# A change to a kernel

A Trainium2 kernel in raw Bass. Each change is traced through the code before it is run; then its result is given, and at the end why.

## The inputs

From the reference program:

~~~python
kernel_name = 'mk_seq_postln_d4_jaxref_r8_20bae8'
~~~

The reference program's inputs, by name, type and shape:

~~~text
L0_attn_x: float32 [4, 512, 128]
L0_attn_Wq: float32 [1024, 128]
L0_attn_Wk: float32 [1024, 128]
L0_attn_Wv: float32 [1024, 128]
L0_attn_Wa: float32 [1024, 128]
L0_attn_ba: float32 [1024]
L0_attn_Wb: float32 [16, 128]
L0_attn_bb: float32 [16]
L0_attn_Wg: float32 [1024, 128]
L0_attn_Wo: float32 [128, 1024]
L0_attn_qcw: float32 [1024, 1, 4]
L0_attn_qcb: float32 [1024]
L0_attn_kcw: float32 [1024, 1, 4]
L0_attn_kcb: float32 [1024]
L0_attn_vcw: float32 [1024, 1, 4]
L0_attn_vcb: float32 [1024]
L0_attn_ln_w: float32 [64]
L0_attn_ln_b: float32 [64]
L0_ffn_w1_w: float32 [512, 128]
L0_ffn_w1_s: float32 [512]
L0_ffn_w2_w: float32 [512, 128]
L0_ffn_w2_s: float32 [512]
L0_ffn_h1_w: float32 [512, 512]
L0_ffn_h1_s: float32 [512]
L0_ffn_h2_w: float32 [512, 512]
L0_ffn_h2_s: float32 [512]
L0_ffn_w3_w: float32 [128, 512]
L0_ffn_w3_s: float32 [128]
L1_attn_Wq: float32 [128, 128]
L1_attn_bq: float32 [128]
L1_attn_Wk: float32 [128, 128]
L1_attn_bk: float32 [128]
L1_attn_Wv: float32 [128, 128]
L1_attn_bv: float32 [128]
L1_attn_Wo: float32 [128, 128]
L1_attn_bo: float32 [128]
L1_attn_Wpk: float32 [128, 128]
L1_attn_bpk: float32 [128]
L1_attn_Wpq: float32 [128, 128]
L1_attn_bpq: float32 [128]
L1_attn_rel_emb: float32 [128, 128]
L1_ffn_t_emb: float32 [4, 128]
L1_ffn_sw1: float32 [128, 256]
L1_ffn_sb1: float32 [256]
L1_ffn_sw3: float32 [128, 256]
L1_ffn_sb3: float32 [256]
L1_ffn_sw2: float32 [256, 128]
L1_ffn_sb2: float32 [128]
L1_ffn_w1: float32 [8, 128, 128]
L1_ffn_b1: float32 [8, 128]
L1_ffn_w2: float32 [8, 128, 128]
L1_ffn_b2: float32 [8, 128]
L2_attn_time_maa_x: float32 [1, 1, 128]
L2_attn_time_maa_w: float32 [1, 1, 128]
L2_attn_time_maa_k: float32 [1, 1, 128]
L2_attn_time_maa_v: float32 [1, 1, 128]
L2_attn_time_maa_r: float32 [1, 1, 128]
L2_attn_time_maa_w1: float32 [128, 128]
L2_attn_time_maa_w2: float32 [4, 32, 128]
L2_attn_time_decay: float32 [1, 1, 128]
L2_attn_time_decay_w1: float32 [128, 64]
L2_attn_time_decay_w2: float32 [64, 128]
L2_attn_time_faaaa: float32 [8, 16]
L2_attn_W_r: float32 [128, 128]
L2_attn_W_k: float32 [128, 128]
L2_attn_W_v: float32 [128, 128]
L2_attn_W_o: float32 [128, 128]
L2_attn_ln_g: float32 [128]
L2_attn_ln_b: float32 [128]
L2_ffn_W: float32 [128, 128]
L2_ffn_b: float32 [128]
L2_ffn_V_r: float32 [128, 32]
L2_ffn_C: float32 [128, 32]
L3_attn_wq: float32 [128, 128]
L3_attn_wk: float32 [128, 128]
L3_attn_wv: float32 [128, 128]
L3_ffn_Ws1: float32 [128, 512]
L3_ffn_bs1: float32 [512]
L3_ffn_Ws2: float32 [256, 128]
L3_ffn_bs2: float32 [128]
L3_ffn_We1: float32 [12, 128, 768]
L3_ffn_be1: float32 [12, 768]
L3_ffn_We2: float32 [12, 384, 128]
L3_ffn_be2: float32 [12, 128]
L3_ffn_Wr: float32 [128, 12]
L3_ffn_br: float32 [12]
~~~

## The kernel

This version passes the check below. Parts that the changes do not touch are left out, as marked.

~~~python
import itertools
from contextlib import ExitStack
import numpy as np
import concourse.bass as bass
from concourse import mybir
F32 = mybir.dt.float32
BF16 = mybir.dt.bfloat16
ALU = mybir.AluOpType
ACT = mybir.ActivationFunctionType
AXX = mybir.AxisListType.X
P = 128
B, T = 4, 512
# ... lines 13 to 52 left out
def layernorm(c, loads):
# ... lines 54 to 60 left out
    with ExitStack() as ctx:
# ... lines 62 to 91 left out
        def _(eng):
            for b in range(B):
                eng.wait_ge(mean, base + b + 1)
                eng.tensor_tensor(D[:, b, :], c.R[:, b, :], c.ps[:, b, :], ALU.subtract).then_inc(centred, 1)
# ... lines 96 to 135 left out
def ternary_ffn(c):
# ... lines 137 to 157 left out
    SPAN, ROW = 64, 256
    c.bands = [[c.nc.dram_tensor(f"da_bands{i}{j}", (UNITS * P * ROW,), F32, kind="Internal").ap() for j in range(2)] for i in range(2)]
    with ExitStack() as ctx:
# ... lines 161 to 184 left out
        def _(eng):
# ... lines 186 to 199 left out
            def last(b):
                eng.wait_ge(act_done, acts["gelu", b, 1, HT - 1])
                for k in range(HT):
                    mm = eng.matmul(c.ps[:, 4, :], w3[:, k, :], H3[:, k, :], start=k == 0, stop=k == HT - 1)
                mm.then_inc(tiles, 1)
            eng.wait_ge(loaded, 16 * len(pairs))
            for b in range(B):
                for m in ORDER:
                    if m == 3 and b:
                        last(b - 1)
# ... lines 210 to 214 left out
            last(B - 1)
# ... lines 216 to 371 left out
def routed_ffn(c):
# ... lines 373 to 386 left out
    with ExitStack() as ctx:
# ... lines 388 to 454 left out
        def _(eng):
            eng.wait_ge(s["scattered"], 16 * 2 * NT)
            for i, (first, last) in enumerate(FETCH):
                if i:
                    eng.wait_ge(s["fetched"], 16 * i)
                eng.dma_start(XS[:, first:last, :], slots[first * P:last * P, :].rearrange("(j p) x -> p j x", p=P)).then_inc(s["fetched"], 16)
# ... lines 461 to 612 left out
        def _(eng):
# ... lines 614 to 635 left out
            eng.tensor_tensor(part[:, 0, :], top[:, 1, :], top[:, 0, :], ALU.subtract).then_inc(s["gap"], 1)
# ... lines 637 to 646 left out
            step(eng.tensor_tensor(begins[:, :], ends[:, :], count[:, :], ALU.subtract))
            step(eng.tensor_tensor(upto[:, :, :], upto[:, :, :], each[:, :, :], ALU.subtract))
# ... lines 649 to 723 left out
def rwkv_attention(c):
# ... lines 725 to 732 left out
    with ExitStack() as ctx:
# ... lines 734 to 949 left out
        def _(eng):
            def x(b):
                return c.X[:, b, PAD:PAD + T]
            def shift(b):
                eng.tensor_tensor(xx[:, :], c.X[:, b, PAD - 1:PAD + T - 1], x(b), ALU.subtract).then_inc(chain, 1)
# ... lines 955 to 985 left out
            def centre(b):
                eng.wait_ge(ym, b + 1)
                eng.wait_ge(yo, 2 * b + 1)
                eng.tensor_tensor(centred[:, :], Y[:, :], TAIL, ALU.subtract).then_inc(yc, 1)
# ... lines 990 to 1059 left out
UNITS = QT * QUAD
def rotary_attention(c):
    d = c.dram
    NITER = B * GROUPS
    SIDES, PARTS, ROWS = 2, 3, 64
# ... lines 1065 to 1070 left out
    names = ("loaded", "projected", "multiplied", "pooled", "cast", "split", "written", "packed0", "packed1", "packed2", "scores",
             "maxima", "turned", "kept", "parted", "shifts", "tscores", "exps", "mixed", "tokens", "values",
# ... lines 1073 to 1079 left out
    with ExitStack() as ctx:
# ... lines 1081 to 1084 left out
        F = c.sb("ra_F", [P, SIDES, T], ctx)
        split = bf16("ra_split", [P, SIDES, PARTS, T], ctx)
# ... lines 1087 to 1132 left out
        def _(eng):
            def write_queries(b):
                eng.wait_ge(s["split"], b * SIDES + 1)
                for part, first, times in REPEATED:
                    eng.dma_start(parts[b % 2][0, first:first + times].rearrange("i p t -> p i t"),
                                  split[:, 0, part, :].unsqueeze(1).to_broadcast([P, times, T])).then_inc(s["written"], 16)
            def write_keys(b):
                eng.wait_ge(s["split"], b * SIDES + 2)
                for first, count in CYCLED:
                    eng.dma_start(parts[b % 2][1, first:first + count].rearrange("i p t -> p i t"),
                                  split[:, 1, 0:count, :]).then_inc(s["written"], 16)
# ... lines 1144 to 1179 left out
        def _(eng):
            def project(b, i):
                if b >= 2:
                    eng.wait_ge(s["multiplied"], b * NPROJ + i)
                eng.matmul(ps[:, project_bank(b, i), :], W[:, i, :], c.X[:, b, PAD:PAD + T], start=True, stop=True).then_inc(s["projected"], 1)
# ... lines 1185 to 1223 left out
            def transposed(V):
# ... lines 1225 to 1228 left out
                if V >= 3:
                    eng.wait_ge(s["exps"], V - 2)
                eng.matmul(ps[:, tscore_bank(V), :], KS[0:DEPTH, g, h, k * P:(k + 1) * P], QS[0:DEPTH, g, h, :],
                           start=True, stop=True).then_inc(s["tscores"], 1)
            def mix(m, k):
# ... lines 1234 to 1238 left out
                eng.wait_ge(s["exps"], UNITS * m + QUAD * k + QUAD)
# ... lines 1240 to 1295 left out
        def _(eng):
            def high(b, j):
                eng.wait_ge(s["pooled"], 2 * (b * SIDES + j) + 1)
                if b:
                    eng.wait_ge(s["written"], 16 * WRITES * b)
                eng.activation(split[:, j, 0, :], F[:, j, :], ACT.Copy).then_inc(s["cast"], 1)
            def middle(b, j):
                eng.wait_ge(s["pooled"], 2 * (b * SIDES + j) + 2)
                eng.activation(split[:, j, 1, :], F[:, j, :], ACT.Copy).then_inc(s["cast"], 1)
# ... lines 1305 to 1320 left out
            def exponential(m, v):
# ... lines 1322 to 1325 left out
                eng.activation(PT[:, k % 2, h, :], ps[:, tscore_bank(UNITS * m + v), :], ACT.Exp).then_inc(s["exps"], 1)
# ... lines 1327 to 1355 left out
        def _(eng):
            def total(b, j):
                eng.wait_ge(s["multiplied"], b * NPROJ + 2 * j + 2)
                eng.wait_ge(s["split"], (b - 1) * SIDES + SIDES)
                eng.tensor_tensor(F[:, j, :], tmp[:, 2 * j, :], tmp[:, 2 * j + 1, :], ALU.add).then_inc(s["pooled"], 1)
            def rest(b, j):
                eng.wait_ge(s["cast"], 2 * (b * SIDES + j) + 1)
                eng.tensor_tensor(F[:, j, :], F[:, j, :], split[:, j, 0, :], ALU.subtract).then_inc(s["pooled"], 1)
            def last(b, j):
                eng.wait_ge(s["cast"], 2 * (b * SIDES + j) + 2)
                eng.tensor_tensor(split[:, j, 2, :], F[:, j, :], split[:, j, 1, :], ALU.subtract).then_inc(s["split"], 1)
            def part(m):
                eng.wait_ge(s["kept"], m + 1)
                eng.tensor_tensor(shift[:, :], shift[:, :], shifts[:, 0, :], ALU.subtract).then_inc(s["parting"], 1)
# ... lines 1370 to 1372 left out
                eng.tensor_tensor(shifts[:, 2, :], shift[:, :], shifts[:, 1, :], ALU.subtract).then_inc(s["parted"], 1)
            for j in range(SIDES):
                total(1, j)
                rest(1, j)
                last(1, j)
            part(0)
            for m in range(NITER):
# ... lines 1380 to 1388 left out
                if g == 3 and b + 2 < B:
                    last(b + 2, 0)
                    total(b + 2, 1)
                if g == 0 and b and b + 1 < B:
                    last(b + 1, 1)
        @block.vector
        def _(eng):
            def multiply(b, i):
                if b >= 1:
                    eng.wait_ge(s["pooled"], 2 * ((b - 1) * SIDES + i // 2) + 1)
                eng.wait_ge(s["projected"], b * NPROJ + i + 1)
                eng.tensor_tensor(tmp[:, i, :], rope[:, i, :], ps[:, project_bank(b, i), :], ALU.mult).then_inc(s["multiplied"], 1)
            def first_total(j):
                eng.wait_ge(s["multiplied"], 2 * j + 2)
                eng.tensor_tensor(F[:, j, :], tmp[:, 2 * j, :], tmp[:, 2 * j + 1, :], ALU.add).then_inc(s["pooled"], 1)
            def first_rest(j):
                eng.wait_ge(s["cast"], 2 * j + 1)
                eng.tensor_tensor(F[:, j, :], F[:, j, :], split[:, j, 0, :], ALU.subtract).then_inc(s["pooled"], 1)
            def first_last(j):
                eng.wait_ge(s["cast"], 2 * j + 2)
                eng.tensor_tensor(split[:, j, 2, :], F[:, j, :], split[:, j, 1, :], ALU.subtract).then_inc(s["split"], 1)
            def maximum(m, u):
                if u == 0 and m >= 2:
                    eng.wait_ge(s["turned"], m - 1)
                eng.wait_ge(s["scores"], UNITS * m + u + 1)
                eng.tensor_reduce(top[:, m % 2, u:u + 1], ps[:, score_bank(UNITS * m + u), :], AXX, ALU.max, negate=True).then_inc(s["maxima"], 1)
            def invert(b, bank, i, pieces):
                cols = slice(i * T // pieces, (i + 1) * T // pieces)
                eng.wait_ge(s["placed"], 2 * b + 1)
                eng.reciprocal(ratio[:, cols], ps[:, bank, cols]).then_inc(s["divided"], 1)
            def divide(b, bank, pieces):
                eng.wait_ge(s["placed"], 2 * b + 2)
                eng.wait_ge(s["divided"], divided(b) + pieces)
                eng.tensor_tensor(ratio[:, :], ps[:, bank, :], ratio[:, :], ALU.mult).then_inc(s["divided"], 1)
            def finish(b, pieces):
                eng.wait_ge(s["divided"], divided(b) + pieces + 1)
                eng.tensor_tensor(c.R[:, b, :], c.X[:, b, PAD:PAD + T], ratio[:, :], ALU.add)
            eng.wait_ge(s["roped"], 32)
            multiply(0, 0)
            multiply(0, 1)
            first_total(0)
            multiply(0, 2)
            first_rest(0)
            multiply(0, 3)
            first_last(0)
            first_total(1)
            multiply(1, 0)
            first_rest(1)
            multiply(1, 1)
            first_last(1)
            multiply(1, 2)
            multiply(1, 3)
            for m in range(LEAD):
                for u in range(UNITS):
                    maximum(m, u)
            for m in range(NITER):
                b, g = m // GROUPS, m % GROUPS
                for v in range(UNITS):
                    if m + LEAD < NITER:
                        maximum(m + LEAD, v)
                    if g == 0 and b and v in (8, 10, 12, 14):
                        invert(b - 1, SIDE_BANK, (v - 8) // 2, PIECES)
                    if g == 1 and b and v == 8:
                        divide(b - 1, SIDE_BANK, PIECES)
                    if g == 1 and b and v == 10:
                        finish(b - 1, PIECES)
                    if g >= 2 and b + 2 < B and v in (8, 12):
                        multiply(b + 2, 2 * (g - 2) + (v == 12))
            invert(B - 1, 0, 0, 1)
            divide(B - 1, 1, 1)
            finish(B - 1, 1)
def relative_attention(c):
    d, nc = c.dram, c.nc
    SPAN, BAND = 64, 192
    ROW = SPAN + BAND
    WIDE = 3 * SPAN + P
    NITER = B * GROUPS
    TOTAL = NITER * UNITS
    LAST = NITER * QT
    AHEAD, BEHIND, STAGES, RING = 5, 2, 3, 6
    LEAD = AHEAD * QUAD
    PARTS, BLOCKS, ROWS, FIXED, UPPER = 3, 8, 64, 96, 67
    QUERIES, KEYS = range(2)
    SIDES = 2
    CHOSEN, SELECTED, JUMPED = 6, 11, 13
    TABLED = JUMPED + 4 + 4
    CLEARED, BLANKED = 8, 2
    QUERIES_SPLIT, KEYS_SPLIT = 4, 3
    CASTS, POOLED, SIDED, PROJECTED = 5, 7, 3, 4
# ... lines 1478 to 1484 stand in the diff
    PK, PQ = 2, 3
    parts = [nc.dram_tensor(f"da_parts{i}", (SIDES, GROUPS, BLOCKS * QUAD * DH, T), BF16, kind="Internal").ap() for i in range(2)]
    steps = [nc.dram_tensor(f"da_steps{i}", (2 * HEADS, PARTS, T), BF16, kind="Internal").ap() for i in range(2)]
    table_parts = nc.dram_tensor("da_table_parts", (2, BLOCKS, P, BAND), BF16, kind="Internal").ap()
    fixed_parts = nc.dram_tensor("da_fixed_parts", (HEADS, PARTS, BAND), BF16, kind="Internal").ap()
    def skewed(buf, t, half):
        first = (t * QUAD * P + half * 64) * ROW + SPAN
        return bass.AP(buf.tensor, buf.offset + first, [[ROW - 1, 64], [P * ROW, QUAD], [1, BAND]])
    def bf16(name, shape, ctx):
        return ctx.enter_context(nc.sbuf_tensor(name, shape, BF16))
    with ExitStack() as ctx:
        W = c.sb("da_W", [P, 3, P], ctx)
        place = c.sb("da_place", [P, GROUPS, P], ctx)
        bias = c.sb("da_bias", [P, 4], ctx)
        bv = c.sb("da_bv", [P, P], ctx)
        bo = c.sb("da_bo", [P, 1], ctx)
        heads = c.sb("da_heads", [P, HEADS], ctx)
        PT = c.sb("da_PT", [P, 2, QUAD, T], ctx)
        early = PT[:, :, :, :].rearrange("p s h t -> p (s h t)")
        rel = early[:, 0:256].rearrange("p (k x) -> p k x", k=2)
        Wp = early[:, 256:512].rearrange("p (k x) -> p k x", k=2)
        pairs = [(Wp, d["da_Wp"]), (rel, d["da_rel"]), (bias[:, :], d["da_bias"]), (W[:, :, :], d["da_W"]), (heads[:, :], d["da_heads"]),
                 (bv[:, :], d["da_bv"]), (bo[:, :], d["da_bo"]), (place[:, :, :], d["da_place"])]
        AT = bf16("da_AT", [P, HEADS, BAND], ctx)
        Q = bf16("da_Q", [P, 2, GROUPS, QUAD, T], ctx)
        K = bf16("da_K", [P, GROUPS, QUAD, T], ctx)
        QL, QU = Q[:, 0, :, :, :], Q[:, 1, :, :, :]
        packed_ones = 1.0019378662109375
        def operand(tile, first, last):
            return tile[first:last, :, :, :].rearrange("p g h t -> p (g h t)")
        def clear(eng, rows, value):
            eng.memset(rows.bitcast(F32), value).then_inc(s["cleared"], 1)
        def half_ones(eng, half):
            clear(eng, QL[FIXED:P, half * GROUPS // 2:(half + 1) * GROUPS // 2, :, :].rearrange("p g h t -> p (g h t)"), packed_ones)
        def relative_pool_blanks(eng):
            clear(eng, operand(K, ROWS, FIXED), packed_ones)
            clear(eng, operand(K, FIXED, P), 0.0)
            half_ones(eng, 0)
            eng.wait_ge(s["cleared"], 3)
            clear(eng, AT[ROWS:, :, :].rearrange("p h x -> p (h x)"), 0.0)
            eng.wait_ge(s["cleared"], 4)
            half_ones(eng, 1)
        ends = c.sb("da_ends", [P, 1], ctx)
        chosen = c.sb("da_chosen", [P, HEADS], ctx)
        raised = c.sb("da_raised", [P, 2, 2, HEADS], ctx)
        jump = c.sb("da_jump", [2 * HEADS, 1], ctx)
        ps = c.ps
        pkq = early[:, 512:768].rearrange("p (k x) -> p k x", k=2)
        tables = early[:, 768:1152].rearrange("p (k x) -> p k x", k=2)
        fixed = early[0:HEADS, 2048:2240]
        A_table, B_table = tables[:, 0, :], tables[:, 1, :]
        count = [0]
        def relative_tensor_tables(eng):
            eng.wait_ge(s["loaded"], 16 * len(pairs))
            eng.matmul(ps[:, 1, 0:P], Wp[:, 0, :], rel[:, 0, :], start=True, stop=True)
            eng.matmul(ps[:, 1, P:2 * P], Wp[:, 1, :], rel[:, 1, :], start=True, stop=True).then_inc(s["projected"], 1)
            for _ in range(4):
                eng.matmul(ps[:, 3, :], c.ones_mean[:, :], c.R[:, 0, :], start=True, stop=True)
            eng.wait_ge(s["tables"], CHOSEN)
            eng.matmul(ps[0:HEADS, 2, 0:BAND], chosen[:, :], tables[:, 0, :], start=True, stop=True).then_inc(s["projected"], 1)
            for _ in range(4):
                eng.matmul(ps[:, 3, :], c.ones_mean[:, :], c.R[:, 0, :], start=True, stop=True)
        def relative_vector_tables(eng, b):
            def table(ins):
                count[0] += 1
                ins.then_inc(s["tables"], 1)
            def settled():
                eng.wait_ge(s["tables"], count[0])
            pk, pq = pkq[:, 0, :], pkq[:, 1, :]
            pk_low, pk_up, pq_low, pq_up = pk[:, 0:1], pk[:, P - 1:P], pq[:, P - 1:P], pq[:, 0:1]
            if b == 0:
                table(eng.memset(raised[:, :, :, :], 0.0))
                table(eng.memset(jump[:, :], 0.0))
                eng.wait_ge(s["loaded"], 16 * len(pairs))
                eng.wait_ge(s["projected"], 1)
                table(eng.tensor_tensor(pkq[:, :, :], ps[:, 1, 0:2 * P].rearrange("p (k x) -> p k x", k=2),
                                        bias[:, PK:PQ + 1].unsqueeze(2).to_broadcast([P, 2, P]), ALU.add))
                settled()
            elif b == 1:
                table(eng.tensor_scalar(chosen[:, :], heads[:, :], pq_low, -scale, ALU.mult, ALU.mult))
                table(eng.tensor_scalar(A_table[:, 0:P], pk, pk_low, None, ALU.subtract))
                table(eng.tensor_scalar(A_table[:, P:], pk_up.to_broadcast([P, BAND - P]), pk_low, None, ALU.subtract))
                assert count[0] == CHOSEN, count
                table(eng.tensor_tensor(ends[:, 0:1], bias[:, Wq:Wq + 1], pq_low, ALU.add))
            elif b == 2:
                table(eng.tensor_scalar(B_table[:, 0:SPAN + 1], pq_up.to_broadcast([P, SPAN + 1]), pq_low, scale, ALU.subtract, ALU.mult))
                table(eng.tensor_scalar(B_table[:, SPAN + 1:], pq[:, 0:P - 1], pq_low, scale, ALU.subtract, ALU.mult))
# ... lines 1572 to 1575 left out
        F = c.sb("da_F", [P, SIDES, T], ctx)
        split = bf16("da_split", [P, SIDES, PARTS, T], ctx)
# ... lines 1578 to 1586 left out
        wide = c.sb("da_wide", [P, UNITS, 32], ctx)
# ... lines 1588 to 1608 left out
        def projections(b, i):
            return TABLE_PRODUCTS + PROJECTED * b + i
# ... lines 1611 to 1629 left out
        def wide_tile(t):
            return wide[:, t * QUAD:(t + 1) * QUAD, :].rearrange("p h c -> p (h c)")
        def copied(eng, U):
            eng.wait_ge(s["probs_s" if U % 2 else "probs_v"], U // 2 + 1)
        @block.sync
        def _(eng):
# ... lines 1636 to 1638 left out
            def write_queries(m):
                b, g = m // GROUPS, m % GROUPS
                eng.wait_ge(s["pooled"], POOLED * b + QUERIES_SPLIT)
                buf, at = group(m, QUERIES)
                rows = slice(g * QUAD * DH, (g + 1) * QUAD * DH)
                for part, first, times in REPEATED:
                    dst = bass.AP(buf, at + first * BLOCK, [[T, QUAD * DH], [BLOCK, times], [1, T]])
                    eng.dma_start(dst, split[rows, QUERIES, part, :].unsqueeze(1).to_broadcast([QUAD * DH, times, T])).then_inc(s["written"], 16)
                if g == 0:
                    eng.wait_ge(s["pooled"], POOLED * (b + 1))
                    eng.dma_start(steps[b % 2], step_split[:, :, :]).then_inc(s["written"], 16)
            def write_keys(m):
                b, g = m // GROUPS, m % GROUPS
                eng.wait_ge(s["pooled"], POOLED * b + KEYS_SPLIT)
                buf, at = group(m, KEYS)
                rows = slice(g * QUAD * DH, (g + 1) * QUAD * DH)
                for first, count in CYCLED:
                    dst = bass.AP(buf, at + first * BLOCK, [[T, QUAD * DH], [BLOCK, count], [1, T]])
                    eng.dma_start(dst, split[rows, KEYS, 0:count, :]).then_inc(s["written"], 16)
            def pack(m):
# ... lines 1659 to 1663 left out
                for tile, side in ((K, KEYS), (QL, QUERIES)):
# ... lines 1665 to 1681 left out
            def write_bands(j):
                M, t = j // QT, j % QT
                eng.wait_ge(s["ab_copied"], (j + 1) * QUAD)
# ... lines 1685 to 1705 left out
            eng.wait_ge(s["emptied"], 1)
# ... lines 1707 to 1735 left out
        def _(eng):
            def prepared(b, i, w):
                bank = ps[:, prepared_bank(b, i), :]
                eng.matmul(bank, W[:, w, :], c.X[:, b, PAD:PAD + T], start=True, stop=True).then_inc(s["projected"], 1)
            def steps_up(b):
# ... lines 1741 to 1744 left out
                for side in (QUERIES, KEYS):
                    mm = eng.matmul(bank, raised[:, side, :, :].rearrange("p k h -> p (k h)"), F[:, side, :],
                                    start=side == QUERIES, stop=side == KEYS)
                mm.then_inc(s["projected"], 1)
            def tokens(b):
# ... lines 1750 to 1752 left out
                mm.then_inc(s["projected"], 1)
            def band(v):
# ... lines 1755 to 1759 left out
                if v >= 2:
                    eng.wait_ge(s["ab_copied"], v - 1 if v < LEAD else v)
# ... lines 1762 to 1764 left out
            def score(U):
# ... lines 1766 to 1768 left out
                first, edge, last = t * P, (t + 1) * P, (t + 1) * P + SPAN
                at, at_lo, at_hi = slice(first, edge), slice(first, first + 64), slice(first + 64, edge)
                if u == 0:
                    eng.wait_ge(s["wide"], doubled(m))
# ... lines 1773 to 1775 left out
                if U >= 3:
                    eng.wait_ge(s["exps"], U - 2)
                eng.matmul(bank[:, 0:edge], QL[:, g, h, at], K[:, g, h, 0:edge], start=True, stop=False)
                if t < QT - 1:
                    eng.matmul(bank[:, last:], QU[:, g, h, at], K[:, g, h, last:], start=False, stop=False)
                    eng.matmul(lo[:, edge:last], QU[:, g, h, at_lo], K[:, g, h, edge:last], start=False, stop=False)
                    eng.matmul(hi[:, edge:last], QL[:, g, h, at_hi], K[:, g, h, edge:last], start=False, stop=False)
# ... lines 1783 to 1786 left out
            def turn(U):
                eng.wait_ge(s["exps"], U + 1)
# ... lines 1789 to 1793 left out
            def mix(S, blocks):
                m, t = S // QT, S % QT
                b, g = m // GROUPS, m % GROUPS
                if blocks[0] == 0:
                    if t == 0:
                        eng.wait_ge(s["sided"], SIDED * (b + 1))
                        if m:
                            eng.wait_ge(s["normed"], m)
# ... lines 1802 to 1810 left out
            def invert(m):
                eng.wait_ge(s["wide"], widened(m))
                if m:
                    eng.wait_ge(s["added_up"], m + 1)
# ... lines 1815 to 1819 left out
            def put(m):
                eng.wait_ge(s["normed"], m + 1)
# ... lines 1822 to 1828 left out
            eng.wait_ge(s["emptied"], 1)
            for v in range(LEAD):
                band(v)
            eng.wait_ge(s["blanked"], BLANKED)
            score(0)
            score(1)
            for m in range(NITER + 1):
                b, g = m // GROUPS, m % GROUPS
                for u in range(UNITS):
# ... lines 1838 to 1853 left out
                    if g == 0 and b + 1 < B and m < NITER:
                        if u == 11:
                            if m:
                                eng.wait_ge(s["added_up"], m + 1)
# ... lines 1858 to 1863 left out
                    if g == 1 and b + 1 < B and u == 0:
                        eng.wait_ge(s["cast"], CASTS * (b + 1) + 3)
                        tokens(b + 1)
        @block.scalar
        def _(eng):
            def pack_tables():
# ... lines 1870 to 1879 left out
                eng.wait_ge(s["emptied"], 1)
# ... lines 1881 to 1884 left out
            def high(b, j):
# ... lines 1886 to 1888 left out
                eng.activation(split[:, j, 0, :], F[:, j, :], ACT.Copy).then_inc(s["cast"], 1)
            def keep_steps(b):
                eng.wait_ge(s["projected"], projections(b, 3))
                src = ps[0:2 * HEADS, prepared_bank(b, 2), :]
                if b == 0:
                    eng.wait_ge(s["tables"], JUMPED)
                eng.activation(step, src, ACT.Identity, bias=jump[:, 0:1])
                eng.activation(step_split[:, 0, :], src, ACT.Identity, bias=jump[:, 0:1]).then_inc(s["cast"], 1)
            def middle(b, j, after):
                eng.wait_ge(s["pooled"], POOLED * b + after)
                eng.activation(split[:, j, 1, :], F[:, j, :], ACT.Copy).then_inc(s["cast"], 1)
            def band(v):
                j, h = v // QUAD, v % QUAD
                if h == 0 and j >= STAGES:
                    eng.wait_ge(s[f"wrote{j % STAGES}"], 32 * (j // STAGES))
                eng.wait_ge(s["ab"], v + 1)
                eng.activation(AB[:, j % STAGES, h, :, :], ps[:, band_bank(v), 0:2 * BAND].rearrange("p (k x) -> p k x", k=2), ACT.Copy)\
                   .then_inc(s["ab_copied"], 1)
            def exponential(U):
                m, u = U // UNITS, U % UNITS
                eng.wait_ge(s["maxima"], 2 * U + 2)
                if U >= 2:
                    eng.wait_ge(s["probs_t"], U - 1)
                if u == 0 and m >= 2:
                    eng.wait_ge(s["inverted"], m - 1)
                eng.activation(E[:, U % 2, :], ps[:, score_bank(U), :], ACT.Exp, bias=top[:, u:u + 1],
                               accum_out=total[:, m % 2, u:u + 1]).then_inc(s["exps"], 1)
            def copy(U):
                S, h = U // QUAD, U % QUAD
                eng.wait_ge(s["probs_t"], U + 1)
                if S >= 2:
                    eng.wait_ge(s["mixed"], S - 1)
                eng.activation(PT[:, S % 2, h, :], ps[:, 2 + U % 2, :], ACT.Copy).then_inc(s["probs_s"], 1)
            def keep(m):
                eng.wait_ge(s["wide_t"], m + 1)
                if m:
                    eng.wait_ge(s["normed"], m)
                eng.activation(IT[:, :], ps[:, SIDE_BANK, :], ACT.Copy).then_inc(s["wide_c"], 1)
            for j in range(SIDES):
                high(0, j)
            keep_steps(0)
            middle(0, KEYS, 1)
            middle(0, QUERIES, 2)
            pack_tables()
            blank = c.X[:, 0, PAD + T:PAD + T + SPAN].unsqueeze(1).to_broadcast([P, RING * QUAD, SPAN])
            units = across[:, 0:RING * QUAD * WIDE].rearrange("p (u x) -> p u x", x=WIDE)
            eng.activation(units[:, :, 0:SPAN], blank, ACT.Copy)
            eng.activation(across[:, RING * QUAD * WIDE:], c.X[:, 0, PAD + T:PAD + T + SPAN], ACT.Copy)
            for half in range(2):
                corner = units[64 - 64 * half:128 - 64 * half, :, SPAN + (P + SPAN) * half:2 * SPAN + (P + SPAN) * half]
                eng.activation(corner, blank[64 - 64 * half:128 - 64 * half, :, :], ACT.Copy)\
                   .then_inc(s["blanked"], 1)
            for v in range(LEAD):
                band(v)
            for m in range(NITER + 1):
                b, g = m // GROUPS, m % GROUPS
                for u in range(UNITS):
                    U = m * UNITS + u
                    if m < NITER:
                        exponential(U)
                        if U + LEAD < TOTAL:
                            band(U + LEAD)
                    if U and U % 2 == 0 and U <= TOTAL:
                        copy(U - 1)
                    if m and u == 3:
                        keep(m - 1)
                    if g == 0 and b + 1 < B and m < NITER:
                        if u in (13, 14):
                            high(b + 1, u - 13)
                        if u == 15:
                            keep_steps(b + 1)
                    if g == 1 and b + 1 < B and u < 2:
                        middle(b + 1, KEYS if u == 0 else QUERIES, u + 1)
        @block.gpsimd
        def _(eng):
            def less(b, j, cast):
                eng.wait_ge(s["cast"], CASTS * b + cast)
                eng.tensor_tensor(F[:, j, :], F[:, j, :], split[:, j, 0, :], ALU.subtract).then_inc(s["pooled"], 1)
            def last(b, j, cast):
                eng.wait_ge(s["cast"], CASTS * b + cast)
                eng.tensor_tensor(split[:, j, 2, :], F[:, j, :], split[:, j, 1, :], ALU.subtract).then_inc(s["pooled"], 1)
# ... lines 1970 to 1979 stand in the diff
                eng.tensor_copy(step_split[:, 1, :], step).then_inc(s["pooled"], 1)
                eng.wait_ge(s["pooled"], POOLED * b + 6)
                eng.tensor_tensor(step_split[:, 2, :], step, step_split[:, 1, :], ALU.subtract).then_inc(s["pooled"], 1)
            def double(m):
                g = m % GROUPS
                eng.wait_ge(s[f"packed{m % 2}"], 16 * PACKS * (m // 2 + 1))
                eng.tensor_copy(QU[0:ROWS, g, :, :].rearrange("p h t -> p (h t)").bitcast(F32),
                                QL[0:ROWS, g, :, :].rearrange("p h t -> p (h t)").bitcast(F32)).then_inc(s["wide"], 1)
            prepare(0)
            complete(0)
            for m in range(3):
                double(m)
            for m in range(NITER):
                b, g = m // GROUPS, m % GROUPS
                if g == 0 and b + 1 < B:
                    prepare(b + 1)
                    complete(b + 1)
                if m + 3 < NITER:
                    double(m + 3)
                eng.wait_ge(s["inverted"], m + 1)
                if m:
                    eng.wait_ge(s["wide_t"], m)
                eng.tensor_copy(wide[:, :, :], inverse[:, :].unsqueeze(2).to_broadcast([P, UNITS, 32])).then_inc(s["wide"], 1)
        @block.vector
        def _(eng):
            def table(ins):
                count[0] += 1
                ins.then_inc(s["tables"], 1)
            def settled():
                eng.wait_ge(s["tables"], count[0])
            def queries(b):
                eng.wait_ge(s["projected"], projections(b, 1))
                if b:
                    eng.wait_ge(s["pooled"], POOLED * b)
                eng.tensor_scalar(F[:, QUERIES, :], ps[:, prepared_bank(b, 0), :], ends[:, 0:1], scale, ALU.add, ALU.mult).then_inc(s["sided"], 1)
            def keys(b):
                eng.wait_ge(s["projected"], projections(b, 2))
                eng.tensor_scalar(F[:, KEYS, :], ps[:, prepared_bank(b, 1), :], bias[:, Wk:Wk + 1], None, ALU.add).then_inc(s["sided"], 1)
            def values(b):
                eng.wait_ge(s["projected"], projections(b, 4))
                if b >= 2:
                    eng.wait_ge(s["mixed"], QT * GROUPS * (b - 1))
                eng.tensor_tensor(V[:, b % 2, :, 0:P], ps[:, prepared_bank(b, 3), :].rearrange("p (k x) -> p k x", k=QT),
                                  bv[:, :].unsqueeze(1).to_broadcast([P, QT, P]), ALU.add).then_inc(s["sided"], 1)
            def three(fp32, split):
                table(eng.tensor_copy(split(0), fp32))
                settled()
                table(eng.tensor_tensor(fp32, fp32, split(0), ALU.subtract))
                settled()
                table(eng.tensor_copy(split(1), fp32))
                settled()
                table(eng.tensor_tensor(split(2), fp32, split(1), ALU.subtract))
            def maximum(U):
                m, u, b, g, t, h = where(U)
                bank = ps[:, score_bank(U), :]
                first, last = max(t * P - SPAN, 0), min(t * P + P + SPAN, T)
                skip = first - (t * P - SPAN)
                eng.wait_ge(s["scores"], U + 1)
                eng.tensor_tensor(bank[:, first:last], bank[:, first:last], window[:, slot(U), skip:skip + last - first],
                                  ALU.add).then_inc(s["maxima"], 1)
                eng.wait_ge(s["maxima"], 2 * U + 1)
                eng.tensor_reduce(top[:, u:u + 1], bank, AXX, ALU.max, negate=True).then_inc(s["maxima"], 1)
            def copy(U):
                S, h = U // QUAD, U % QUAD
                eng.wait_ge(s["probs_t"], U + 1)
                if S >= 2:
                    eng.wait_ge(s["mixed"], S - 1)
                eng.tensor_copy(PT[:, S % 2, h, :], ps[:, 2 + U % 2, :]).then_inc(s["probs_v"], 1)
            def invert(m):
                eng.wait_ge(s["exps"], (m + 1) * UNITS)
                if m:
                    eng.wait_ge(s["wide"], widened(m - 1))
                eng.reciprocal(inverse[:, :], total[:, m % 2, :]).then_inc(s["inverted"], 1)
            def norm(m):
                eng.wait_ge(s["wide_c"], m + 1)
                eng.wait_ge(s["mixed"], (m + 1) * QT)
                if m:
                    eng.wait_ge(s["placed"], m)
                eng.tensor_tensor(ON[:, :], ps[:, MIX_BANK, :], IT[:, :], ALU.mult).then_inc(s["normed"], 1)
            def add(m):
                b = m // GROUPS
                eng.wait_ge(s["placed"], m + 1)
                eng.tensor_tensor(c.R[:, b, :], c.R[:, b, :], ps[:, SIDE_BANK, :], ALU.add).then_inc(s["added_up"], 1)
            table(eng.tensor_scalar(raised[:, QUERIES, 0, :], heads[:, :], A_table[:, P:P + 1], None, ALU.mult))
            table(eng.tensor_scalar(raised[:, KEYS, 1, :], heads[:, :], B_table[:, 0:1], None, ALU.mult))
            assert count[0] == SELECTED, count
            eng.wait_ge(s["projected"], TABLE_PRODUCTS)
            table(eng.tensor_copy(fixed[:, :], ps[0:HEADS, 2, 0:BAND]))
            settled()
            table(eng.tensor_copy(jump[0:HEADS, :], fixed[:, P:P + 1]))
            assert count[0] == JUMPED, count
            queries(0)
# ... lines 2072 to 2078 stand in the diff
            eng.memset(V[:, :, :, P:], 0.0).then_inc(s["cleared"], 1)
            values(0)
            eng.wait_ge(s["pooled"], POOLED)
            eng.memset(window[64:128, :, 0:SPAN], 0.0)
            eng.memset(window[0:64, :, SPAN + P:], 0.0)
            eng.tensor_scalar(c.R[:, :, :], c.X[:, :, PAD:PAD + T], bo[:, 0:1], None, ALU.add).then_inc(s["added_up"], 1)
            eng.wait_ge(s["added_up"], 1)
            for m in range(NITER + 1):
                b, g = m // GROUPS, m % GROUPS
                for u in range(UNITS):
                    U = m * UNITS + u
                    if m < NITER:
                        maximum(U)
                    if U >= 2 and U % 2 == 0 and U <= TOTAL:
                        copy(U - 2)
                    if m and u == 0:
                        invert(m - 1)
                    if m and u == 6:
                        norm(m - 1)
                    if m and u == 10:
                        add(m - 1)
                    if g == 0 and b + 1 < B and m < NITER:
                        if u == 12:
                            queries(b + 1)
                        if u == 13:
                            keys(b + 1)
                    if g == 1 and b + 1 < B and u == 1:
                        values(b + 1)
def delta_attention(c):
    d = c.dram
    M = 8
    CP = 32
    NC = T // CP
    CH = 16
    SB = 8
    NP = B * M
    DK = 64
    XC = 2 * CH
    TAPS = PAD + 1
    I = 32
    GR, GP = 4, NP // 4
    UPDATES = (6, 7, 0, 1)
    TURNED = ((2, 3), (4, 4))
    ACROSS = (2, 3)
    LAST_KEYS = range(1, NP // 2, 2)
    BEGUN = 7
    REPEATS = 5
    GC = 2 * SB * CP + SB
    names = ("loaded", "staged_k", "staged_q", "staged_v", "prepared", "beta_ps", "beta", "proj", "evac", "kq", "g", "gt", "kt", "ktc",
             "chain", "y", "w", "t", "wc", "upd", "decayed", "state", "o", "centred", "gate_ps",
             "gate", "var", "log", "scaled", "normed", "wo", "wo_copied", "transposed", "prefix", "prep", "whole",
             "abc", "begun", "halves", "laid")
    s = {n: c.nc.alloc_semaphore(name="dl_" + n) for n in names}
    with ExitStack() as ctx:
        taps = [c.sb(f"dl_taps_{n}", [P, TAPS, M * P], ctx) for n in "kqv"]
        Wa = c.sb("dl_Wa", [P, M * P], ctx)
        Wg = c.sb("dl_Wg", [P, M * P], ctx)
        Wo = c.sb("dl_Wo", [P, M, P], ctx)
        Wb = c.sb("dl_Wb", [P, B, P], ctx)
        vec = c.sb("dl_vec", [P, 4 * M + 3], ctx)
        sums = c.sb("dl_sums", [P, 2, P], ctx)
        parity = c.sb("dl_parity", [P, 2 + GR], ctx)
        beta = c.sb("dl_beta", [P, T + CP], ctx)
        nbeta = c.sb("dl_nbeta", [P, T + CP], ctx)
        kc = c.sb("dl_kc", [P, 2, NP, CH], ctx)
        kkN = c.sb("dl_kkN", [P, NP, 2, CP], ctx)
        kqN = c.sb("dl_kqN", [P, NP, CP, 2], ctx)
        vN = c.sb("dl_vN", [P, CP, NP], ctx)
        aN = c.sb("dl_aN", [P, CP, NP], ctx)
        KT = c.sb("dl_KT", [P, 2, 2, GR, P], ctx)
        WT = c.sb("dl_WT", [P, GR, P], ctx)
        ST = c.sb("dl_ST", [P, NP, DK], ctx)
        Abc = c.sb("dl_Abc", [P, 2, 2, NP, I], ctx)
        GX = c.sb("dl_GX", [P, 2, 2 * GR, GR, XC // 2], ctx)
        Gflat = c.sb("dl_G", [P, GC * 4], ctx)
        G = Gflat[:, 0:2 * CP * CP].rearrange("p (x t) -> p x t", t=CP)
        own = Gflat[:, :].rearrange("p (b y) -> p b y", y=GC)[:, :, 0:2 * SB * CP].rearrange("p b (t s) -> p b t s", s=2 * CP)[:, :, :, 0:SB]
        aT = c.sb("dl_aT", [P, 2, I, 2, SB + 1], ctx)
        first_one = c.sb("dl_first_one", [P, I, 2, SB + 1], ctx)
        F = c.sb("dl_F", [P, 2, I, 2, SB + 1], ctx)
# ... lines 2159 to 2227 left out
        def _(eng):
            def project(m, first, last, fresh):
                for i in range(first, last):
# ... lines 2231 to 2243 left out
            def products_of_keys(m):
                eng.wait_ge(s["kq"], m + 1)
                eng.wait_ge(s["evac"], (m + 1) * PROJ)
                eng.sem_inc(c.past, 1)
# ... lines 2248 to 2266 left out
            def middle(n, e):
                j = 2 * n + e
                eng.wait_ge(s["w"], 2 * j + 1)
                eng.sem_inc(c.past, 1)
# ... lines 2271 to 2274 left out
                eng.sem_inc(c.past, 1)
                for swap in range(2):
                    if swap:
                        eng.wait_ge(s["y"], 6 * j + 5)
                        eng.sem_inc(c.past, 1)
# ... lines 2280 to 2300 left out
            def boundary(n, e):
                j4 = 8 * n + 4 * e
                def next_start(r):
                    eng.wait_ge(s["state"], j4 + max(r + 1, 2 * e))
                    eng.sem_inc(c.past, 1)
                    start(1 - e, r)
                def update(g, k, h, r):
                    rows, cols = slice(32 * r, 32 * r + 32), slice(DK * h, DK * h + DK)
                    at = (2 * g + k) * DK
                    last = (g, k, h) == (GR - 1, 1, 1)
                    mm = eng.matmul(ps[cols, UPDATES[r], at:at + DK], KT[rows, e, k, g, cols],
                                    WT[rows, g, DK * (h ^ k):DK * (h ^ k) + DK], start=False, stop=(g, k) == (GR - 1, 1))
                    if last:
                        mm.then_inc(s["upd"], 1)
                eng.wait_ge(s["w"], 4 * n + 2 * e + 2)
                eng.sem_inc(c.past, 1)
# ... lines 2317 to 2323 left out
                eng.sem_inc(c.past, 1)
# ... lines 2325 to 2330 left out
                if e == 1:
                    eng.wait_ge(s["gt"], 2 * n + 3)
                    eng.sem_inc(c.past, 1)
                    later_products(n + 1)
            def centre(n):
                eng.wait_ge(s["o"], 2 * n + 2)
                eng.sem_inc(c.past, 1)
# ... lines 2338 to 2351 left out
            def out(n):
                eng.wait_ge(s["normed"], n + 1)
                eng.sem_inc(c.past, 1)
# ... lines 2355 to 2412 left out
            eng.sem_inc(c.past, 1)
            later_products(0)
            eng.sem_inc(s["y"], GR)
# ... lines 2416 to 2423 left out
        def _(eng):
            scale = float(DK) ** -0.5
            def evacuate(m, first, last):
                for i in range(first, last):
# ... lines 2428 to 2507 left out
            def scale_decays(m, e):
# ... lines 2509 to 2511 left out
                for t in range(CH):
                    ins = eng.activation(FB[:, e, :, t // SB, t % SB], F[:, e, :, t // SB, t % SB], ACT.Copy, scale=beta_now[:, 1, t:t + 1])
                ins.then_inc(s["prep"], 1)
            def halves(n):
                eng.wait_ge(s["transposed"], 6 * n + 6)
                eng.activation(half[:, :, :], F[:, :, :, 0, SB], ACT.Copy).then_inc(s["halves"], 1)
# ... lines 2518 to 2566 left out
        def _(eng):
# ... lines 2568 to 2585 left out
            def accumulate(m, e):
                at = 2 * m + e + 1
                flat = "p i u t -> p (i u t)"
                eng.tensor_tensor_scan(F[:, e, :, :, :].rearrange(flat), aT[:, e, :, :, :].rearrange(flat), first_one[:, :, :, :].rearrange(flat),
                                       0.0, ALU.mult, ALU.add).then_inc(s["transposed"], 1)
                eng.wait_ge(s["transposed"], 3 * at - (0 if e or m == 0 else 1))
                eng.tensor_tensor(whole[:, e, :], F[:, e, :, 0, SB], F[:, e, :, 1, SB], ALU.mult).then_inc(s["prefix"], 1)
# ... lines 2593 to 2595 left out
            def prepare_first(e):
# ... lines 2597 to 2604 left out
                eng.tensor_tensor(FB[:, e, :, :, :], F[:, e, :, :, 0:SB],
                                  half_of(nbeta, 0, e).rearrange("p (u t) -> p u t", t=SB).unsqueeze(1).to_broadcast([P, I, 2, SB]), ALU.mult)\
                   .then_inc(s["prep"], 1)
            def inputs(j, e, u, at):
# ... lines 2609 to 2611 left out
                eng.tensor_tensor(queries, Y[:, times, :][:, 1::2, :].rearrange("p t i -> p i t"), F[:, e, :, u, 1:], ALU.mult)
# ... lines 2613 to 2627 left out
            def middle(n, e):
# ... lines 2629 to 2633 left out
                eng.tensor_tensor(ahead, ahead, F[:, e, :, 1, SB].unsqueeze(2).to_broadcast([P, I, SB]), ALU.mult).then_inc(s["begun"], 1)
# ... lines 2635 to 2696 left out
            def norm(n):
# ... lines 2698 to 2701 left out
                eng.scalar_tensor_tensor(Q[:, :].rearrange("p (m x) -> p x m", m=M), D[:, :].rearrange(by_row, m=M), vec[:, LB:LB + 1],
                                         gate[:, :, :].rearrange("p t n -> p (t n)").rearrange(by_row, m=M), ALU.add, ALU.mult)\
                   .then_inc(s["normed"], 1)
# ... lines 2705 to 2885 left out
~~~

## The check

Each version is built for the chip and then run in the instruction-level simulator with its race detector on. The run must end, and the outputs must be finite and agree with the reference within bounds. A version can fail by a data race, a semaphore race, a deadlock, NaN or inf, wrong values, a read of memory that it has not written, or a refusal by the build. The simulator fills memory that was never written with NaN and refuses most reads of bytes that still belong to an earlier tile. The race detector takes semaphore waits and drains, with what follows from them, as order. Queue order serves between TensorE's matmuls and transposes, except in the row-tile case below; on another engine it does not order a compute instruction's write after an earlier compute instruction's read, whatever the distance. It also counts as data races, when nothing orders them, two engines on one PSUM bank and 32-partition quadrant, reads included; two matmuls from different row tiles of one tiling mode into one bank and quadrant; and two Pool instructions in which different Q7 cores both read or both write the same 16 partitions, the cores being counted from each operand's start partition. A wait on an engine's compute instruction covers its earlier compute instructions. Most reads of SBUF or PSUM bytes last written under another tensor's name are refused, padding included.

## Change 1, to the kernel above

~~~diff
--- before.py
+++ after.py
@@ -1478,7 +1478,7 @@
     TABLE_PRODUCTS = 2
     names = ("loaded", "written", "packed0", "packed1", "wrote0", "wrote1", "wrote2", "windows0", "windows1", "projected", "ab", "cleared",
              "scores", "probs_t", "mixed", "wide_t", "placed", "tables", "sided", "maxima", "probs_v", "inverted",
-             "normed", "added_up", "cast", "ab_copied", "exps", "probs_s", "wide_c", "pooled", "wide", "blanked", "emptied")
+             "normed", "added_up", "cast", "ab_copied", "exps", "probs_s", "wide_c", "pooled", "wide", "blanked", "emptied", "halved")
     s = {n: c.sem("da_" + n) for n in names}
     scale = (DH * 3) ** -0.5
     Wq, Wk, Wv = range(3)
@@ -1970,10 +1970,20 @@
             def prepare(b):
                 eng.wait_ge(s["projected"], projections(b, 3))
                 less(b, KEYS, 2)
-                less(b, QUERIES, 2)
+                if b:
+                    less(b, QUERIES, 2)
+                else:
+                    eng.wait_ge(s["pooled"], 1)
+                    eng.wait_ge(s["halved"], 1)
+                    eng.sem_inc(s["pooled"], 1)
             def complete(b):
                 last(b, KEYS, 4)
-                last(b, QUERIES, 5)
+                if b:
+                    last(b, QUERIES, 5)
+                else:
+                    eng.wait_ge(s["pooled"], 3)
+                    eng.wait_ge(s["halved"], 2)
+                    eng.sem_inc(s["pooled"], 1)
                 eng.wait_ge(s["cast"], CASTS * b + 3)
                 eng.tensor_tensor(step, step, step_split[:, 0, :], ALU.subtract).then_inc(s["pooled"], 1)
                 eng.wait_ge(s["pooled"], POOLED * b + 5)
@@ -2072,7 +2082,12 @@
             keys(0)
             three(tables[:, :, :], lambda i: table_split[:, :, i, :])
             settled()
+            eng.wait_ge(s["projected"], projections(0, 3))
+            eng.wait_ge(s["cast"], 1)
+            eng.tensor_tensor(F[:, QUERIES, :], F[:, QUERIES, :], split[:, QUERIES, 0, :], ALU.subtract).then_inc(s["halved"], 1)
             three(fixed[:, :], lambda i: fixed_split[:, i, :])
+            eng.wait_ge(s["cast"], CASTS)
+            eng.tensor_tensor(split[:, QUERIES, 2, :], F[:, QUERIES, :], split[:, QUERIES, 1, :], ALU.subtract).then_inc(s["halved"], 1)
             assert count[0] == TABLED, count
             clear(eng, BT[ROWS:, :, :].rearrange("p h x -> p (h x)"), 0.0)
             eng.memset(operand(QU, ROWS, P).bitcast(F32), 0.0).then_inc(s["emptied"], 1)
~~~

### Trace

1. The diff, hunk by hunk.
- Hunk 1 adds the semaphore name "halved" to `names` in `relative_attention`.
- Hunk 2 (GpSimd, `prepare` and `complete`): for b = 0, `less(0, QUERIES, 2)` becomes waits on `pooled >= 1` and `halved >= 1` and a `sem_inc(s["pooled"], 1)`. `last(0, QUERIES, 5)` becomes waits on `pooled >= 3` and `halved >= 2` and another `sem_inc`.
- Hunk 3 (VectorE): after the first `three` and `settled()`, waits on `projected >= projections(0, 3)` and `cast >= 1`, then `F[:, QUERIES] -= split[:, QUERIES, 0]` (halved 1). After the second `three`, a wait on `cast >= CASTS`, then a write of `split[:, QUERIES, 2]` (halved 2). No PSUM bank is touched.

2. Counts for b = 0. `QUERIES, KEYS = range(2)` gives 0 and 1. ScalarE increments `cast` in this order: high(0,0) 1, high(0,1) 2, keep_steps 3, middle(KEYS) 4, middle(QUERIES) 5, matching `CASTS` = 5. GpSimd increments `pooled`: less KEYS 1, `sem_inc` 2, last KEYS 3, `sem_inc` 4, step subtract 5, copy 6, subtract 7, matching `POOLED` = 7. `KEYS_SPLIT` = 3 and `QUERIES_SPLIT` = 4 keep their meaning. For b = 1 and b = 3 `if b:` takes the old lines, with `pooled` running 8 to 14 and 22 to 28. The totals are unchanged.

3. Can a `sem_inc` overtake an engine increment of `pooled`? The Trainium skill, page "PSUM — Partial Sum Buffer", states that a sequencer instruction waits only for earlier instructions to be dispatched, not completed. A bare `sem_inc` could therefore land before less KEYS finishes. The line `eng.wait_ge(s["pooled"], 1)` stands before it, and only less KEYS can supply that 1. The increment to 3 comes from `last(0, KEYS, 4)`, which waits `cast >= 4` and is issued after the `sem_inc`. The second `sem_inc` stands behind `eng.wait_ge(s["pooled"], 3)`. The increment to 5 comes from an instruction issued after it. Each value 1 to 5 has one possible producer.

4. First new subtract: earlier accesses to its operands. It reads `split[:, QUERIES, 0]`, written by high(0,0), which also reads `F[:, QUERIES]`. `cast >= 1` is exactly that instruction's completion. TensorE's `steps_up(0)` reads `F[:, side, :]` too. `projections(0, 3)` = 2 + 0 + 3 = 5, the count `keep_steps` awaits before reading that product, so the matmul read is finished before the overwrite. The earlier write of `F[:, QUERIES]` by `queries(0)` is on the same engine; `settled()` waits on a later VectorE instruction, which covers it. The removed `less` waited `cast >= 2`, needed only for KEYS, and `less(b, KEYS, 2)` retains it. All three hazards are closed.

5. Reader of the new `F[:, QUERIES]`. `middle(0, QUERIES, 2)` waits `pooled >= 2`, whose `sem_inc` stands behind `halved >= 1`, an increment attached to the subtract itself. The chain of waits is unbroken.

6. Second new subtract. It reads `F[:, QUERIES]` and `split[:, QUERIES, 1]`; `cast >= 5` is middle(QUERIES), which follows halved 1 by step 5. It writes `split[:, QUERIES, 2]`, read by `write_queries` after `pooled >= 4`, which stands behind `halved >= 2`. The next writer of `F[:, QUERIES]` is `queries(1)`, behind `eng.wait_ge(s["pooled"], POOLED * b)` = 7, which follows halved 2. The wait of `high(1, 0)` is in lines left out; it writes part 0, last read by the first subtract, which `pooled >= 2` already covers on ScalarE. Later writes of part 1 by `middle(1, QUERIES, 2)` wait `pooled >= 9`. GpSimd's `last(1, QUERIES, 5)` rewrites part 2 after its own wait on halved 2. No access is left loose.

7. Concurrent accesses by GpSimd. While VectorE works on side 0, GpSimd works on `F[:, KEYS]` and `split[:, KEYS]`, a different column range of the same tensors. The bytes are disjoint and in SBUF, so the bank rule for PSUM does not apply. The Trainium skill, page "SBUF — State Buffer", states that a VectorE instruction with two SBUF inputs and a GpSimd read block one another for the length of an instruction; that is a delay only.

8. Can the first pair of new VectorE waits close a cycle? `projected >= 5` needs `steps_up(0)`, which reads `raised` and `F`, produced by table entries up to `SELECTED` = 11 and by `queries(0)` and `keys(0)`, all earlier in the VectorE stream. `cast >= 1` needs `queries(0)`. The waits of `steps_up`, `high` and TensorE's opening sequence are left out. In the printed TensorE lines `eng.wait_ge(s["emptied"], 1)` directly precedes the `band` loop, which reads operands built from `step_split`-era data of batch 0; `write_queries` and `pooled >= 7` depend on projection 5 through `keep_steps`. Nothing printed places `steps_up(0)` behind `emptied`.

9. Can `cast >= 5` close a cycle? The dependencies by hand:
- cast 3: `keep_steps(0)` needs `projected >= 5` and `tables >= JUMPED` = 13, reached before `queries(0)`.
- pooled 1: `prepare(0)` needs `projected >= 5` and `cast >= 2`.
- cast 4: needs pooled 1.
- pooled 2: needs halved 1, issued earlier on VectorE.
- cast 5: needs pooled 2.
`pack_tables()`, with its wait on `emptied`, comes after both `middle` calls on ScalarE. On GpSimd, `relative_pool_blanks` waits `cleared >= 3` and `>= 4`, met by its own first four clears, so it does not need VectorE's later clear of `BT`. The GpSimd wait on halved 2 needs only cast 5. `tables` still reaches `TABLED` = 21, since neither new instruction goes through `table`; the second `three` issues its four entries before the new wait. The printed lines form no cycle.

10. Did the delay reorder increments of `cleared`? VectorE's clears of `BT` and `V` now come later than before, behind `cast >= 5`. That wait follows pooled 2 on GpSimd. The call site of `relative_pool_blanks` is left out; a later start of VectorE's clears adds order and removes none.

11. Legality and values. Both instructions are `tensor_tensor` with SBUF operands starting at partition 0, the same form as `first_rest` and `first_last` on VectorE in `rotary_attention`. Both inputs start in the same quadrant. `F` minus its bf16 rounding is exact in fp32, and the last part is rounded to bf16, so an engine difference touches only the third part's final bit. One more semaphore is allocated; the Trainium skill's top page gives 256 per core, and the total of the kernel cannot be formed from the printed lines. No buffer is added, and every byte read is written earlier under its own name.

12. Weighing. No fault follows from the printed lines. The remaining exposure is a cycle through the unprinted TensorE opening, then a semaphore race on `pooled`, which step 3 closes. The riskiest new access is the VectorE overwrite of `F[:, QUERIES, :]` against TensorE's read in `steps_up(0)`, closed by `eng.wait_ge(s["projected"], projections(0, 3))`. The version is expected to pass.

Verdict before the run: it passes the check (chance of passing: 85 in 100).

### Result

The version passed the check. It also gave the right result on a Trainium2 chip.

## Why change 1 passed

A near version failed with a semaphore race:

~~~text
SemaphoreRace: Activation (I-24457) waits for semaphore $182 da_pooled >= 1, which can be met by Pool (I-26298) (incremented it to 1) and also by Pool (I-26300) (incremented it to 2): on hardware the wait may pass after either.
~~~

From that version to this one:

~~~diff
--- before.py
+++ after.py
@@ -1974,4 +1974,5 @@
                     less(b, QUERIES, 2)
                 else:
+                    eng.wait_ge(s["pooled"], 1)
                     eng.wait_ge(s["halved"], 1)
                     eng.sem_inc(s["pooled"], 1)
@@ -1981,4 +1982,5 @@
                     last(b, QUERIES, 5)
                 else:
+                    eng.wait_ge(s["pooled"], 3)
                     eng.wait_ge(s["halved"], 2)
                     eng.sem_inc(s["pooled"], 1)
~~~

The weak place was the bare `eng.sem_inc(s["pooled"], 1)` that replaces an increment once attached to a GpSimd subtract. The Trainium skill, page "PSUM — Partial Sum Buffer", classes semaphore operations as sequencer-only and states that such an instruction waits only for earlier ones to be dispatched, not completed. That rule decides the case, and the message agrees with it.

In `prepare(0)`, `less(b, KEYS, 2)` must supply value 1 and the `sem_inc` value 2. The wait on `halved >= 1` covers VectorE's subtract on side 0 only, not the completion of the KEYS subtract. The line `eng.wait_ge(s["pooled"], 1)` supplies that order.

The near version lacks it. Its message shows Activation I-24457 waiting for `da_pooled >= 1`, likely `middle(0, KEYS, 1)`, met by either I-26298 (likely the KEYS subtract) or I-26300 (likely the `sem_inc`). Released by the second, ScalarE could copy `F[:, KEYS]` before the subtraction ends. Before the change both increments hung on engine instructions of one queue, and the check lets a wait on such an instruction cover earlier ones.

`eng.wait_ge(s["pooled"], 3)` does the same in `complete(0)`. It holds the second `sem_inc` behind `last(b, KEYS, 4)`, protecting `write_keys`, which waits for `KEYS_SPLIT` = 3. Removing that line alone was not run.

The trace in hindsight. The forecast was right. Step 3 decided it, naming both guarding waits, though not the exposed waiter `middle(0, KEYS, 1)`. The counts hold on recount: 5, 9, 21, 22 to 28.

Step 6's "last read by the first subtract" was unsupported: `write_queries` reads `split[rows, QUERIES, part, :]` later, after `pooled >= 4`, and `REPEATED`, which is left out, likely includes part 0. Its "No access is left loose" was not shown either: no printed line shows that the waits it names for batch 1's rewrites of parts 1 and 2 cover such reads by `write_queries`. Steps 4, 8 and 10 also rested on left-out lines, and step 8's account of what `band` reads was a guess.

Step 12 ranked the overwrite against `steps_up(0)` riskiest; removing that wait was not run, while the near run failed on `pooled`. The pass settles the doubts on a cycle and on the semaphore total.

To carry over. When work moves to another engine and a bare `sem_inc` keeps the old count, check that it is ordered after the increment before it, as by a wait for the preceding value, or after every wait that counts that increment, so that each value waited on has a single possible producer.
